# A change to a kernel

A Trainium2 kernel in Tile for eight cores. Each change is traced through the code before it is run; then its result is given, and at the end why.

## The inputs

From the reference program:

~~~python
kernel_name = 'mk_audio_tower_d1_tok_audfeat768_r4_da238d'
~~~

The reference program's inputs, by name, type and shape, before any split over the cores:

~~~text
x: bfloat16 [64, 256, 192]
L0_tok_W_w: bfloat16 [192, 192]
L0_tok_W_b: bfloat16 [192]
L0_tok_b: bfloat16 [192]
L0_tok_V_w: bfloat16 [1, 192]
L0_tok_V_b: bfloat16 [1]
L0_tok_P_w: bfloat16 [192, 192]
L0_tok_P_b: bfloat16 [192]
L0_attn_basis_w: bfloat16 [64, 192]
L0_attn_core: bfloat16 [64, 64]
L0_attn_head_residual: bfloat16 [12, 64, 64]
L0_attn_value_w: bfloat16 [192, 192]
L0_attn_value_b: bfloat16 [192]
L0_ffn_gate_weight: bfloat16 [8, 192]
L0_ffn_gate_bias: bfloat16 [8]
L0_ffn_w1: bfloat16 [8, 128, 192]
L0_ffn_w2: bfloat16 [8, 192, 128]
L0_ffn_w3: bfloat16 [8, 128, 192]
L0_ffn_sw1: bfloat16 [128, 192]
L0_ffn_sw2: bfloat16 [192, 128]
L0_ffn_sw3: bfloat16 [128, 192]
~~~

## The kernel

This version passes the check below.

~~~python
import concourse.bass as bass
import concourse.tile as tile
from concourse import mybir
from concourse.libnrt import (
    PhysicalAddress,
    get_dma_mask_from_physical,
    logical_to_physical_core_id,
)
F32 = mybir.dt.float32
BF = mybir.dt.bfloat16
FH = mybir.dt.float16
AF = mybir.ActivationFunctionType
OP = mybir.AluOpType
AX = mybir.AxisListType
NB = 8
P = 127
D = 192
NH = 12
E = 9
EPS = 1e-5
def input_shard_spec():
    every = ("core_a", "core_b", "hbm")
    return {
        "x": (every, None, None),
        "L0_ffn_w1": (every, None, None),
        "L0_ffn_w3": (every, None, None),
        "L0_ffn_w2": (every, None, None),
    }
def _gather_route(arm):
    me = arm.logical % 8
    dst = logical_to_physical_core_id(arm.logical - me, arm.node_id_4, trn_type="TRN2")
    src = logical_to_physical_core_id(arm.logical, arm.node_id_4, trn_type="TRN2")
    pa = PhysicalAddress.from_phys(dst)
    return me, pa.rid, pa.pnc, get_dma_mask_from_physical(src, dst)
def kernel(tc, ins, outs):
    nc = tc.nc
    out = outs[0][:]
    ins = {k: v[:] for k, v in ins.items()}
    with (
        tc.tile_pool(name="const", bufs=1) as cp,
        tc.tile_pool(name="work", bufs=2) as wp,
        tc.tile_pool(name="small", bufs=3) as sp,
        tc.tile_pool(name="ps", bufs=1, space=bass.MemoryType.PSUM) as ps,
    ):
        _body(tc, nc, ins, out, cp, wp, sp, ps)
def _body(tc, nc, ins, out, cp, wp, sp, ps):
    V, S, G, T, SY = nc.vector, nc.scalar, nc.gpsimd, nc.tensor, nc.sync
    nbufs = {"s": 4, "c": 2, "m": 2}
    def small(tag, dtype=F32):
        return ps.tile([128, 512] if dtype == F32 else [128, 1024], dtype, name=tag, tag=tag, bufs=nbufs[tag])
    x = ins["x"]
    xt = cp.tile([128, NB, 2, D], BF, name="xt")
    xs = cp.tile([128, NB, 2, D], BF, name="xs")
    W1 = cp.tile([128, 192], BF, name="W1")
    W1x = cp.tile([128, 192], BF, name="W1x")
    W2z = cp.tile([128, 192], BF, name="W2z")
    W2y = cp.tile([128, 192], BF, name="W2y")
    BDn = cp.tile([128, 128], BF, name="BDn")
    Ww = ins["L0_tok_W_w"]
    ident = cp.tile([128, 128], BF, name="ident")
    G.memset(ident[:], 0.0)
    G.affine_select(out=ident[:], in_=ident[:], compare_op=OP.not_equal, fill=1.0, base=0,
                    pattern=[[-1, 128]], channel_multiplier=1)
    idh = cp.tile([128, 128], FH, name="idh")
    G.tensor_copy(out=idh[:], in_=ident[:])
    V.memset(W2z[64:128, :], 0.0)
    V.memset(W2y[0:64, :], 0.0)
    S.dma_start(out=W1[:], in_=Ww[0:128, :])
    S.dma_start(out=W2z[0:64, :], in_=Ww[128:192, :])
    for b0, n in ((0, 2), (2, 2), (4, 4)):
        if b0 == 4:
            SY.dma_start(out=W2y[64:128, :], in_=Ww[128:192, :])
        SY.dma_start(out=xt[:, b0:b0 + n], in_=x[b0:b0 + n].rearrange("b (j l) f -> j b l f", l=2))
    vec = cp.tile([128, 2, 3], BF, name="vec")
    srcs = (ins["L0_tok_W_b"], ins["L0_tok_b"], ins["L0_tok_V_w"][0])
    for k in range(3):
        S.dma_start(out=vec[:, 0, k:k + 1], in_=srcs[k][0:128].unsqueeze(1))
    for k in range(3):
        for l in range(2):
            G.dma_start(out=vec[64 * l:64 * l + 64, 1, k:k + 1], in_=srcs[k][128:192].unsqueeze(1))
    vb_bc = cp.tile([128, 1], BF, name="vbb")
    G.dma_start(out=vb_bc[:], in_=ins["L0_tok_V_b"].partition_broadcast(128))
    bas = cp.tile([64, D], BF, name="bas")
    SY.dma_start(out=bas[:], in_=ins["L0_attn_basis_w"][:, :])
    val = cp.tile([96, 2, D], BF, name="val")
    SY.dma_start(out=val[:], in_=ins["L0_attn_value_w"].rearrange("(c p) f -> p c f", p=96))
    Paug = cp.tile([96, 2, 193], BF, name="Paug")
    SY.dma_start(out=Paug[:, :, 0:192], in_=ins["L0_tok_P_w"].rearrange("(c p) f -> p c f", p=96))
    SY.dma_start(out=Paug[:, :, 192:193], in_=ins["L0_tok_P_b"].rearrange("(c p one) -> p c one", p=96, one=1))
    core = cp.tile([64, 64], BF, name="core")
    SY.dma_start(out=core[:], in_=ins["L0_attn_core"][:, :])
    hr = cp.tile([64, NH, 64], BF, name="hr")
    SY.dma_start(out=hr[:], in_=ins["L0_attn_head_residual"].rearrange("h r s -> r h s"))
    for h in range(2):
        b0 = 4 * h
        SY.dma_start(out=xs[0:P, b0:b0 + 4],
                     in_=x[b0:b0 + 4, 2:256, :].rearrange("b (j l) f -> j b l f", l=2))
    vbias = cp.tile([128, D], BF, name="vbias")
    SY.dma_start(out=vbias[:], in_=ins["L0_attn_value_b"].partition_broadcast(128))
    gw = cp.tile([8, D], BF, name="gw")
    SY.dma_start(out=gw[:], in_=ins["L0_ffn_gate_weight"][:, :])
    gbias = cp.tile([128, 8], BF, name="gbias")
    SY.dma_start(out=gbias[:], in_=ins["L0_ffn_gate_bias"].partition_broadcast(128))
    w13 = cp.tile([128, 2, 2, D], BF, name="w13")
    w2n = cp.tile([96, 2, 2, 128], BF, name="w2n")
    for k, (n1, n3, n2) in enumerate((("L0_ffn_w1", "L0_ffn_w3", "L0_ffn_w2"), ("L0_ffn_sw1", "L0_ffn_sw3", "L0_ffn_sw2"))):
        a1, a3, a2 = ((ins[n][0] if k == 0 else ins[n]) for n in (n1, n3, n2))
        SY.dma_start(out=w13[:, k, 0, :], in_=a1)
        SY.dma_start(out=w13[:, k, 1, :], in_=a3)
        SY.dma_start(out=w2n[:, k], in_=a2.rearrange("(c p) i -> p c i", p=96))
    WT = cp.tile([128, 6, 128], BF, name="WT")
    WA, WB, BD = WT[:, 0:3], WT[:, 3:5], WT[:, 5]
    biasT = cp.tile([128, 2], F32, name="biasT")
    Vc = cp.tile([128, 3], BF, name="Vc")
    warm = cp.tile([128, 512], BF, name="warm")
    def fill(n):
        wps = small("m")
        for _ in range(n):
            T.matmul(wps[:], lhsT=warm[:, 0:128], rhs=warm[:], start=True, stop=True, skip_group_check=True)
    def prep_tok():
        V.memset(warm[:], 0.0)
        fill(8)
        V.memset(W1x[:], 0.0)
        V.memset(BDn[:], 0.0)
        V.memset(Vc[:], 0.0)
        V.tensor_copy(out=W1x[:, 64:128], in_=W1[:, 128:192])
    def prep_w():
        pw = small("m", BF)
        V.tensor_copy(out=BDn[0:64, 0:64], in_=W2z[0:64, 128:192])
        V.tensor_copy(out=BDn[64:128, 64:128], in_=W2y[64:128, 128:192])
        fill(1)
        for k, m in enumerate((W1[:, 0:128], W2z[:, 0:128], W2y[:, 0:128], W1x[:, 64:192], W1x[:, 0:128], BDn[:])):
            T.transpose(pw[:, 128 * k:128 * k + 128], m, ident[:])
        V.tensor_copy(out=WT[:].rearrange("p a n -> p (a n)"), in_=pw[:, 0:768])
    def prep_vec():
        V.tensor_tensor(out=biasT[:], in0=vec[:, :, 0], in1=vec[:, :, 1], op=OP.add)
    def prep_vc():
        V.tensor_copy(out=Vc[:, 0:1], in_=vec[:, 0, 2:3])
        for l in range(2):
            V.tensor_copy(out=Vc[64 * l:64 * l + 64, 1 + l:2 + l], in_=vec[64 * l:64 * l + 64, 1, 2:3])
    xTa = cp.tile([128, 2, 2, 512], BF, name="xTa")
    xTb = cp.tile([128, 2, 512], BF, name="xTb")
    A1 = cp.tile([128, 2, 2, 512], BF, name="A1")
    A2 = cp.tile([128, 2, 512], BF, name="A2")
    w = cp.tile([128, NB, 4], F32, name="w")
    B = cp.tile([128, NB, 4, P], FH, name="B")
    attT = cp.tile([128, 2, NB * P], FH, name="attT")
    G.memset(attT[96:97, 1, :], 1.0)
    xc = [wp.tile([128, 4, 2, 64], BF, name="xc", tag="xc") for _ in range(2)]
    def tok_x(h):
        for q in (0, 2):
            i = V.tensor_copy(out=xc[h][:, q:q + 2], in_=xt[:, 4 * h + q:4 * h + q + 2, :, 128:192])
        return i
    def tok_a(h):
        ta, tb = small("s", BF), small("s", BF)
        for q in range(4):
            T.transpose(tb[:, q * 128:q * 128 + 128], xt[:, 4 * h + q, 1, 0:128], ident[:])
        S.copy(out=xTb[:, h, :], in_=tb[:, 0:512])
        for q in range(4):
            T.transpose(ta[:, q * 128:q * 128 + 128], xt[:, 4 * h + q, 0, 0:128], ident[:])
            T.transpose(ta[:, 512 + q * 128:640 + q * 128], xc[h][:, q].rearrange("p l f -> p (l f)"), ident[:])
        return V.tensor_copy(out=xTa[:, h].rearrange("p l n -> p (l n)"), in_=ta[:])
    def tok_b(h):
        for l in range(2):
            a = small("s")
            T.matmul(a[:], lhsT=WA[:, 0, :], rhs=(xTb[:, h, :] if l else xTa[:, h, 0, :]), start=True, stop=False)
            T.matmul(a[:], lhsT=WB[:, l, :], rhs=xTa[:, h, 1, :], start=False, stop=True)
            S.activation(out=A1[:, h, l, :], in_=a[:], func=AF.Tanh, bias=biasT[:, 0:1])
        a2 = small("s")
        T.matmul(a2[:], lhsT=WA[:, 1, :], rhs=xTa[:, h, 0, :], start=True, stop=False)
        T.matmul(a2[:], lhsT=WA[:, 2, :], rhs=xTb[:, h, :], start=False, stop=False)
        T.matmul(a2[:], lhsT=BD[:], rhs=xTa[:, h, 1, :], start=False, stop=True)
        S.activation(out=A2[:, h], in_=a2[:], func=AF.Tanh, bias=biasT[:, 1:2])
    def tok_c(h):
        sc = small("c")
        for q in range(4):
            for s in range(2):
                c0 = q * 4 + 2 * s
                n0 = q * 128 + s
                T.matmul(sc[0:P, c0:c0 + 2], lhsT=A2[:, h, n0:n0 + P], rhs=Vc[:, 1:3], start=True, stop=False, skip_group_check=True)
                for l in range(2):
                    mm = T.matmul(sc[0:P, c0 + l:c0 + l + 1], lhsT=A1[:, h, l, n0:n0 + P], rhs=Vc[:, 0:1], start=False, stop=True, skip_group_check=True)
        return mm, sc
    def tok_s(h, sc):
        s4 = sp.tile([128, 4, 4], F32, name="s4")
        V.tensor_scalar(out=s4[0:P].rearrange("p a b -> p (a b)"), in0=sc[0:P, 0:16], scalar1=vb_bc[0:P], scalar2=None, op0=OP.add)
        mx = sp.tile([128, 4], F32, name="mx4")
        V.tensor_reduce(out=mx[0:P], in_=s4[0:P], axis=AX.X, op=OP.max)
        V.tensor_tensor(out=s4[0:P], in0=s4[0:P], in1=mx[0:P].unsqueeze(2).to_broadcast([P, 4, 4]), op=OP.subtract)
        e4 = sp.tile([128, 4, 4], F32, name="e4")
        S.activation(out=e4[0:P], in_=s4[0:P], func=AF.Exp)
        z4 = sp.tile([128, 4], F32, name="z4")
        V.tensor_reduce(out=z4[0:P], in_=e4[0:P], axis=AX.X, op=OP.add)
        r4 = sp.tile([128, 4], F32, name="r4")
        V.reciprocal(out=r4[0:P], in_=z4[0:P])
        V.tensor_tensor(out=w[0:P, 4 * h:4 * h + 4, :], in0=e4[0:P], in1=r4[0:P].unsqueeze(2).to_broadcast([P, 4, 4]), op=OP.mult)
        for q in range(4):
            b = 4 * h + q
            if q >= 2 and h == 0:
                V.tensor_tensor(out=B[0:P, b], in0=idh[0:P, 0:P].unsqueeze(1).to_broadcast([P, 4, P]),
                                in1=w[0:P, b, :].unsqueeze(2).to_broadcast([P, 4, P]), op=OP.mult)
                continue
            G.affine_select(out=B[0:P, b], in_=w[0:P, b, :].unsqueeze(2).to_broadcast([P, 4, P]),
                            compare_op=OP.is_equal, fill=0.0, base=0, pattern=[[0, 4], [-1, P]], channel_multiplier=1)
    def tok_d(h):
        at = [small("s"), small("s")]
        for q in range(4):
            b = 4 * h + q
            for c in range(2):
                for k in range(4):
                    src = (xt if k < 2 else xs)[0:P, b, k % 2, 96 * c:96 * c + 96]
                    mm = T.matmul(at[c][0:96, q * P:q * P + P], lhsT=src, rhs=B[0:P, b, k, :], start=(k == 0), stop=(k == 3))
        return at
    def tok_e(h, at):
        V.tensor_copy(out=attT[0:96, 0, h * 508:h * 508 + 508], in_=at[0][0:96, 0:508])
        S.copy(out=attT[0:96, 1, h * 508:h * 508 + 508], in_=at[1][0:96, 0:508])
    R = cp.tile([96, 2, 512], FH, name="R")
    Wall = cp.tile([128, 2, 512], FH, name="Wall")
    Mh = cp.tile([128, NH, 64], BF, name="Mh")
    basc = cp.tile([64, D], FH, name="basc")
    valc = cp.tile([96, 2, D], FH, name="valc")
    G.memset(R[:, :, 0:192], 0.0)
    for c in range(2):
        G.tensor_copy(out=R[:, c, 96 * c:96 * c + 96], in_=ident[0:96, 0:96])
    def prep_proj():
        bm = sp.tile([64, 1], F32, name="bm")
        V.tensor_reduce(out=bm[:], in_=bas[:], axis=AX.X, op=OP.add)
        V.tensor_scalar(out=bm[:], in0=bm[:], scalar1=1.0 / D, scalar2=None, op0=OP.mult)
        V.tensor_scalar(out=basc[:], in0=bas[:], scalar1=bm[:], scalar2=None, op0=OP.subtract)
        vm = sp.tile([96, 2], F32, name="vm")
        V.tensor_reduce(out=vm[:], in_=val[:], axis=AX.X, op=OP.add)
        V.tensor_scalar(out=vm[:], in0=vm[:], scalar1=1.0 / D, scalar2=None, op0=OP.mult)
        for c in range(2):
            V.tensor_scalar(out=valc[:, c, :], in0=val[:, c, :], scalar1=vm[:, c:c + 1], scalar2=None, op0=OP.subtract)
    def prep_r():
        rp = small("m", FH)
        for c in range(2):
            o = c * 256
            T.transpose(rp[0:96, o:o + 64], basc[:, 96 * c:96 * c + 96], idh[0:64, 0:64])
            for c2 in range(2):
                T.transpose(rp[0:96, o + 64 + 96 * c2:o + 160 + 96 * c2], valc[:, c2, 96 * c:96 * c + 96], idh[0:96, 0:96])
        rv = rp[0:96, 0:512].rearrange("p (c n) -> p c n", c=2)
        S.copy(out=R[:, :, 192:256], in_=rv[:, :, 0:64])
        S.copy(out=R[:, :, 256:512], in_=rv[:, :, 0:256])
    def prep_wall():
        for c in range(2):
            m = 96 if c == 0 else 97
            wq = small("m")
            for k in range(2):
                T.matmul(wq[0:m, :], lhsT=Paug[:, k, 96 * c:96 * c + m], rhs=R[:, k, :], start=(k == 0), stop=(k == 1))
            S.copy(out=Wall[0:m, c, :], in_=wq[0:m, :])
    hs = cp.tile([64, 64], F32, name="hs")
    def prep_hs():
        V.tensor_reduce(out=hs[:], in_=hr[:].rearrange("p h s -> p s h"), axis=AX.X, op=OP.add)
    def prep_head():
        G.memset(Mh[64:128], 0.0)
        cm = sp.tile([64, 64], F32, name="cm")
        V.tensor_tensor(out=cm[:], in0=core[:], in1=hs[:], op=OP.subtract)
        V.tensor_scalar(out=cm[:], in0=cm[:], scalar1=1.0 / (8 * NH), scalar2=None, op0=OP.mult)
        V.scalar_tensor_tensor(out=Mh[0:64], in0=hr[:], scalar=0.125, in1=cm[:].unsqueeze(1).to_broadcast([64, NH, 64]),
                               op0=OP.mult, op1=OP.add)
    hl = cp.tile([128, NB, 512], F32, name="hl")
    vaug = cp.tile([128, NB, NH, 17], BF, name="vaug")
    G.memset(vaug[:, :, :, 16:17], 1.0)
    latd = cp.tile([128, NB, 128], BF, name="latd")
    latEO = cp.tile([128, 2, NB * P], BF, name="latEO")
    G.memset(latEO[:], 0.0)
    Qs = cp.tile([128, 6, NB * P], BF, name="Qs")
    mhalf = cp.tile([128, 1], F32, name="mhalf")
    G.memset(mhalf[:], -0.5)
    def rstd_of(st, n):
        mv = sp.tile([128, 2], F32, name="mv")
        V.bn_aggr(out=mv[0:P], in_=st[0:P])
        rs = sp.tile([128, 1], F32, name="rs")
        ve = sp.tile([128, 1], F32, name="ve")
        V.tensor_scalar(out=ve[0:P], in0=mv[0:P, 1:2], scalar1=EPS, scalar2=None, op0=OP.add)
        G.tensor_tensor(out=rs[0:P], in0=ve[0:P], in1=mhalf[0:P], op=OP.pow)
        return mv, rs
    def proj_mm(h):
        for q in range(4):
            b = 4 * h + q
            pj = small("s")
            T.matmul(pj[0:P, :], lhsT=attT[0:96, 0, b * P:b * P + P], rhs=Wall[0:96, 0, :], start=True, stop=False)
            T.matmul(pj[0:P, :], lhsT=attT[0:97, 1, b * P:b * P + P], rhs=Wall[0:97, 1, :], start=False, stop=True)
            S.copy(out=hl[0:P, b, :], in_=pj[0:P, :])
    def proj_st(h):
        mv = sp.tile([128, 4, 2], F32, name="mvp")
        for q in range(4):
            b = 4 * h + q
            st = sp.tile([128, 6], F32, name="st")
            V.bn_stats(out=st[0:P], in_=hl[0:P, b, 0:192])
            V.bn_aggr(out=mv[0:P, q, :], in_=st[0:P])
        return mv
    def proj_rs(h, mv):
        ve = sp.tile([128, 4], F32, name="vep")
        rs = sp.tile([128, 4], F32, name="rsp")
        V.tensor_scalar(out=ve[0:P], in0=mv[0:P, :, 1], scalar1=EPS, scalar2=None, op0=OP.add)
        G.tensor_tensor(out=rs[0:P], in0=ve[0:P], in1=mhalf[0:P].to_broadcast([P, 4]), op=OP.pow)
        return rs
    def proj_ld(h, rs):
        for q in range(4):
            b = 4 * h + q
            V.tensor_scalar(out=latd[0:P, b, :], in0=hl[0:P, b, 192:320], scalar1=rs[0:P, q:q + 1], scalar2=None, op0=OP.mult)
    def proj_v(h, rs):
        for q in range(4):
            b = 4 * h + q
            V.scalar_tensor_tensor(out=vaug[0:P, b, :, 0:16], in0=hl[0:P, b, 320:512].rearrange("p (h e) -> p h e", h=NH),
                                   scalar=rs[0:P, q:q + 1], in1=vbias[0:P].rearrange("p (h e) -> p h e", h=NH), op0=OP.mult, op1=OP.add)
    def proj_lat(h):
        lt = small("c" if h == 0 else "m", BF)
        for q in range(4):
            T.transpose(lt[:, q * 128:q * 128 + P], latd[0:P, 4 * h + q, :], ident[0:P, 0:P])
        hh = slice(h * 508, h * 508 + 508)
        lv = lt[:, 0:512].rearrange("p (q n) -> p q n", q=4)[:, :, 0:P]
        V.tensor_copy(out=latEO[0:64, 0, hh].rearrange("p (q n) -> p q n", q=4), in_=lv[0:64])
        V.tensor_copy(out=latEO[64:128, 1, hh].rearrange("p (q n) -> p q n", q=4), in_=lv[64:128])
    def proj_q(h, prs):
        hh = slice(h * 508, h * 508 + 508)
        for pr in prs:
            qp = small("s" if h == 0 else "m")
            T.matmul(qp[:, 0:508], lhsT=Mh[:, 2 * pr:2 * pr + 2, :], rhs=latEO[:, 0, hh], start=True, stop=True)
            if pr % 2:
                S.copy(out=Qs[:, pr, hh], in_=qp[:, 0:508])
            else:
                V.tensor_copy(out=Qs[:, pr, hh], in_=qp[:, 0:508])
    h2 = cp.tile([128, NB, D], F32, name="h2")
    xn2 = cp.tile([128, NB, D], FH, name="xn2")
    exs, cxs = {}, {}
    def score(b, g):
        bs = slice(b * P, b * P + P)
        ex = wp.tile([128, 2, 381], BF, name="ex", bufs=4)
        for par in range(2):
            sT = small("s")
            T.matmul(sT[0:P, 0:381], lhsT=latEO[:, par, bs], rhs=Qs[:, 3 * g:3 * g + 3, bs], start=True, stop=True)
            S.activation(out=ex[0:P, par, :], in_=sT[0:P, 0:381], func=AF.Exp)
        exs[b, g] = ex
    def ctx(b, g):
        if g == 0:
            cxs[b] = small("c")
        cx, ex = cxs[b], exs.pop((b, g))
        for par in range(2):
            for u in range(3):
                hd = 2 * (3 * g + u) + par
                T.matmul(cx[0:P, hd * 17:hd * 17 + 17], lhsT=ex[0:P, par, u * P:u * P + P], rhs=vaug[0:P, b, hd, :],
                         start=True, stop=True, skip_group_check=True)
    def fin(b):
        cx = cxs.pop(b)
        cv = cx[0:P, 0:204].rearrange("p (h e) -> p h e", h=NH)
        rz = sp.tile([128, NH], F32, name="rz")
        V.reciprocal(out=rz[0:P], in_=cv[:, :, 16])
        cn = sp.tile([128, NH, 16], F32, name="cn")
        V.tensor_tensor(out=cn[0:P], in0=cv[:, :, 0:16], in1=rz[0:P].unsqueeze(2).to_broadcast([P, NH, 16]), op=OP.mult)
        G.tensor_tensor(out=h2[0:P, b, :], in0=cn[0:P].rearrange("p h e -> p (h e)"), in1=hl[0:P, b, 0:192], op=OP.add)
        if b % 2 == 0:
            return
        mv = sp.tile([128, 2, 2], F32, name="mv")
        for u in range(2):
            st = sp.tile([128, 6], F32, name="st")
            V.bn_stats(out=st[0:P], in_=h2[0:P, b - 1 + u, :])
            V.bn_aggr(out=mv[0:P, u, :], in_=st[0:P])
        ve = sp.tile([128, 2], F32, name="ve")
        V.tensor_scalar(out=ve[0:P], in0=mv[0:P, :, 1], scalar1=EPS, scalar2=None, op0=OP.add)
        rs = sp.tile([128, 2], F32, name="rs")
        G.tensor_tensor(out=rs[0:P], in0=ve[0:P], in1=mhalf[0:P].to_broadcast([P, 2]), op=OP.pow)
        for u in range(2):
            V.tensor_scalar(out=xn2[0:P, b - 1 + u, :], in0=h2[0:P, b - 1 + u, :], scalar1=mv[0:P, u, 0:1], scalar2=rs[0:P, u:u + 1],
                            op0=OP.subtract, op1=OP.mult)
    WF = 704
    wown = [cp.tile([128, WF], BF, name=f"wown{k}") for k in range(2)]
    wexp = cp.tile([128, 8, WF], BF, name="wexp")
    def w13T(e, wh, c):
        o = (wh * 2 + c) * 128
        return wexp[:, e, o:o + 128] if e < 8 else wown[1][:, o:o + 128]
    def w2T(e):
        return wexp[:, e, 512:704] if e < 8 else wown[1][:, 512:704]
    gT = cp.tile([96, 2, 8], BF, name="gT")
    def prep_gw():
        pg = small("m", BF)
        for c in range(2):
            T.transpose(pg[0:96, 8 * c:8 * c + 8], gw[:, 96 * c:96 * c + 96], ident[0:8, 0:8])
        V.tensor_copy(out=gT[:], in_=pg[0:96, 0:16].rearrange("p (c e) -> p c e", c=2))
    def pad_w():
        for k in range(2):
            G.memset(wown[k][96:128, 0:512], 0.0)
    def prep_w13(k):
        pt = small("m", BF)
        for wh in range(2):
            for c in range(2):
                o = (wh * 2 + c) * 128
                T.transpose(pt[0:96, o:o + 128], w13[:, k, wh, 96 * c:96 * c + 96], ident[:])
        for c in range(2):
            T.transpose(pt[:, 512 + 96 * c:608 + 96 * c], w2n[:, k, c, :], ident[0:96, 0:96])
        S.copy(out=wown[k][0:96, 0:512], in_=pt[0:96, 0:512])
        S.copy(out=wown[k][:, 512:704], in_=pt[:, 512:704])
    selb = cp.tile([128, 8], F32, name="selb")
    tie = cp.tile([128, 8], F32, name="tie")
    def prep_gate():
        for e in range(8):
            G.memset(tie[:, e:e + 1], -2e-7 * e)
        G.tensor_tensor(out=selb[:], in0=gbias[:], in1=tie[:], op=OP.add)
    cwT_d = nc.dram_tensor("cwT_d", [2, 32, P], BF)
    pieces = ((0, 4), (4, 3), (7, 1))
    stages = [nc.dram_tensor(f"stage{k}", [8, n, P, D], BF)[:] for k, (_, n) in enumerate(pieces)]
    osb = cp.tile([128, NB, D], BF, name="osb")
    cwb = cp.tile([128, 2, 4, 8, P], BF, name="cwb")
    def ffn_norm(h, res):
        xp = small("m", FH)
        for c in range(2):
            for q in range(4):
                T.transpose(xp[0:96, c * 512 + q * 128:c * 512 + q * 128 + P], xn2[0:P, 4 * h + q, 96 * c:96 * c + 96], idh[0:P, 0:P])
        xnT = xnTs[h]
        V.tensor_copy(out=xnT[0:96].rearrange("p c (q n) -> p c q n", q=4),
                      in_=xp[0:96, :].rearrange("p (c q n) -> p c q n", c=2, q=4)[:, :, :, 0:P])
        res.append(xnT)
        yield
        lg = small("m")
        for q in range(4):
            for c in range(2):
                T.matmul(lg[0:P, 8 * q:8 * q + 8], lhsT=xnT[0:96, c, q * P:q * P + P], rhs=gT[:, c, :], start=(c == 0), stop=(c == 1))
        th = sp.tile([128, 32], F32, name="th")
        S.activation(out=th[0:P], in_=lg[0:P, 0:32], func=AF.Tanh, scale=0.5)
        yield
        sg = sp.tile([128, 4, 8], F32, name="sg")
        V.tensor_scalar(out=sg[0:P].rearrange("p a b -> p (a b)"), in0=th[0:P], scalar1=0.5, scalar2=0.5, op0=OP.mult, op1=OP.add)
        sv = sp.tile([128, 4, 8], F32, name="sv")
        V.tensor_tensor(out=sv[0:P], in0=sg[0:P], in1=selb[0:P].unsqueeze(1).to_broadcast([P, 4, 8]), op=OP.add)
        gs = sp.tile([128, 4, 8], F32, name="gs")
        V.memset(gs[0:P, :, 4:8], -1e30)
        svp = sv[0:P].rearrange("p a (g k) -> p a g k", k=2)
        V.tensor_tensor(out=gs[0:P, :, 0:4], in0=svp[:, :, :, 0], in1=svp[:, :, :, 1], op=OP.add)
        m8 = sp.tile([128, 4, 8], F32, name="m8")
        for q in range(4):
            V.max(out=m8[0:P, q, :], in_=gs[0:P, q, :])
        gm = sp.tile([128, 4, 4], F32, name="gm")
        V.tensor_tensor(out=gm[0:P], in0=gs[0:P, :, 0:4], in1=m8[0:P, :, 1:2].to_broadcast([P, 4, 4]), op=OP.is_lt)
        ms = sp.tile([128, 4, 8], F32, name="ms")
        V.scalar_tensor_tensor(out=ms[0:P].rearrange("p a (g k) -> p (a g) k", k=2),
                               in0=gm[0:P].rearrange("p a g -> p (a g)").unsqueeze(2).to_broadcast([P, 16, 2]),
                               scalar=-1e30, in1=sv[0:P].rearrange("p a (g k) -> p (a g) k", k=2), op0=OP.mult, op1=OP.add)
        m9 = sp.tile([128, 4, 8], F32, name="m9")
        for q in range(4):
            V.max(out=m9[0:P, q, :], in_=ms[0:P, q, :])
        sel = sp.tile([128, 4, 8], F32, name="sel")
        V.tensor_tensor(out=sel[0:P], in0=ms[0:P], in1=m9[0:P, :, 1:2].to_broadcast([P, 4, 8]), op=OP.is_ge)
        V.tensor_tensor(out=sel[0:P], in0=sel[0:P], in1=sg[0:P], op=OP.mult)
        sm = sp.tile([128, 4], F32, name="sm")
        V.tensor_reduce(out=sm[0:P], in_=sel[0:P], axis=AX.X, op=OP.add)
        V.tensor_scalar(out=sm[0:P], in0=sm[0:P], scalar1=1e-6, scalar2=None, op0=OP.add)
        rc = sp.tile([128, 4], F32, name="rc")
        V.reciprocal(out=rc[0:P], in_=sm[0:P])
        cw = sp.tile([128, 4, 8], BF, name="cw")
        V.tensor_tensor(out=cw[0:P], in0=sel[0:P], in1=rc[0:P].unsqueeze(2).to_broadcast([P, 4, 8]), op=OP.mult)
        yield
        ct = small("m", BF)
        T.transpose(ct[0:32, 0:P], cw[0:P].rearrange("p a b -> p (a b)"), ident[0:P, 0:P])
        cs = sp.tile([32, P], BF, name="cs")
        V.tensor_copy(out=cs[:], in_=ct[0:32, 0:P])
        SY.dma_start(out=cwT_d[h], in_=cs[:])
        SY.dma_start(out=cwb[:, h].rearrange("p a e n -> p (a e n)"),
                     in_=cwT_d[h].rearrange("a n -> (a n)").partition_broadcast(128))
    xnTs = [cp.tile([128, 2, 508], FH, name=f"xnT{h}") for h in range(2)]
    def pad_x(h):
        G.memset(xnTs[h][96:128], 0.0)
    ggs = [cp.tile([128, E, 508], BF, name=f"gg{h}") for h in range(2)]
    def ffn_up(h, xnT, e):
        gg = ggs[h]
        hp = [small("s"), small("s")]
        for wh in range(2):
            for c in range(2):
                T.matmul(hp[wh][:, 0:508], lhsT=w13T(e, wh, c), rhs=xnT[:, c, :], start=(c == 0), stop=(c == 1))
        sl = wp.tile([128, 508], BF, name="sl", bufs=3)
        S.activation(out=sl[:], in_=hp[0][:, 0:508], func=AF.Silu)
        if e % 2:
            h3 = wp.tile([128, 508], BF, name="h3", bufs=3)
            S.copy(out=h3[:], in_=hp[1][:, 0:508])
            V.tensor_tensor(out=gg[:, e, :], in0=h3[:], in1=sl[:], op=OP.mult)
        else:
            V.tensor_tensor(out=gg[:, e, :], in0=hp[1][:, 0:508], in1=sl[:], op=OP.mult)
    def ffn_cw(h, e):
        g4 = ggs[h][:, e, :].rearrange("p (a n) -> p a n", a=4)
        V.tensor_tensor(out=g4, in0=g4, in1=cwb[:, h, :, e, :], op=OP.mult)
    def ffn_down(h):
        gg = ggs[h]
        for q0, nq in (((0, 2), (2, 2)) if h == 0 else ((0, 2), (2, 1), (3, 1))):
            y = small("c")
            for u in range(nq):
                q = q0 + u
                for i, e in enumerate([8, 0, 1, 2, 3, 4, 5, 6, 7]):
                    T.matmul(y[0:P, u * D:u * D + D], lhsT=gg[:, e, q * P:q * P + P], rhs=w2T(e), start=(i == 0), stop=(i == 8))
            b0 = 4 * h + q0
            V.tensor_tensor(out=osb[0:P, b0:b0 + nq].rearrange("p a d -> p (a d)"), in0=y[0:P, 0:nq * D],
                            in1=h2[0:P, b0:b0 + nq].rearrange("p a d -> p (a d)"), op=OP.add)
    ov = out.rearrange("(r b) p d -> r p b d", b=NB)
    def send(cc, k):
        b0, n_b = pieces[k]
        stage = stages[k]
        hb = slice(b0, b0 + n_b)
        for arm in tc.SwitchCoreId([mybir.EngineType.Pool, mybir.EngineType.SP], n=256):
            me, rid, pnc, mask = _gather_route(arm)
            if me == 0:
                n = 0
                for r in range(1, 8):
                    src = logical_to_physical_core_id(arm.logical + r, arm.node_id_4, trn_type="TRN2")
                    n += bin(get_dma_mask_from_physical(src, int(arm) % 128)).count("1")
                cc.wait_entry_barrier(synchronizes=[stage])
                cc.wait_inc(cc.sems[k], n, acquire=[stage])
                of = out.rearrange("(r b) p d -> r b (p d)", b=NB)
                sf = stage.rearrange("r b p d -> r b (p d)")
                SY.dma_start(out=of[1:8, hb].rearrange("r b n -> r (b n)").rearrange("r (u n) -> r u n", u=16),
                            in_=sf[1:8].rearrange("r b n -> r (b n)").rearrange("r (u n) -> r u n", u=16))
            else:
                cc.remote_dma(stage[me].rearrange("b p d -> p b d"), osb[0:P, hb, :], remote_sem=cc.sems[k],
                              pid=pnc, routing_id=rid, dma_engine_mask=mask)
        SY.dma_start(out=ov[0, :, hb], in_=osb[0:P, hb])
    with tc.manual_schedule(engines={mybir.EngineType.PE, mybir.EngineType.DVE, mybir.EngineType.Activation, mybir.EngineType.Pool}):
        prep_tok()
        tok_x(0)
        prep_w()
        tok_a(0)
        prep_vec()
        fill(2)
        tok_x(1)
        prep_vc()
        tok_b(0)
        prep_proj()
        tok_a(1)
        prep_r()
        mm, sc_0 = tok_c(0)
        tok_s(0, sc_0)
        pad_w()
        tok_b(1)
        prep_hs()
        prep_wall()
        mm, sc_1 = tok_c(1)
        at_0 = tok_d(0)
        prep_w13(0)
        tok_s(1, sc_1)
        tok_e(0, at_0)
        proj_mm(0)
        prep_head()
        mv_0 = proj_st(0)
        rs_0 = proj_rs(0, mv_0)
        at_1 = tok_d(1)
        tok_e(1, at_1)
        prep_gw()
        proj_ld(0, rs_0)
        proj_lat(0)
        proj_q(0, range(6))
        proj_mm(1)
        prep_w13(1)
        mv_1 = proj_st(1)
        rs_1 = proj_rs(1, mv_1)
        proj_v(0, rs_0)
        proj_ld(1, rs_1)
        pad_x(0)
        pad_x(1)
    prep_gate()
    with tc.collective(replica_groups=[list(range(8))], shared_outs=[wexp[:], *stages], sems=4) as cc:
        cc.remote_dma_broadcast_einops(wexp[:], wown[0][:], remote_sem=cc.sems[3], repeat="R p f -> S p R f")
        xn_0, xn_1 = [], []
        n0, n1 = ffn_norm(0, xn_0), ffn_norm(1, xn_1)
        extra = {0: lambda: proj_lat(1), 2: lambda: proj_q(1, range(3)),
                 4: lambda: proj_q(1, range(3, 6)), 6: lambda: proj_v(1, rs_1),
                 9: lambda: cc.wait_inc(cc.sems[3], 16, acquire=[wexp[:]]),
                 11: lambda: next(n0), 13: lambda: next(n0)}
        with tc.manual_schedule(engines={mybir.EngineType.PE}):
            items = [(b, g) for b in range(NB) for g in range(2)]
            score(*items[0])
            score(*items[1])
            for i, (b, g) in enumerate(items):
                if i in extra:
                    extra[i]()
                if i + 2 < 16:
                    score(*items[i + 2])
                ctx(b, g)
                if g == 1:
                    fin(b)
            with tc.high_priority():
                next(n0)
            for e in (8, 0, 1, 2):
                ffn_up(0, xn_0[0], e)
            next(n1)
            ffn_up(0, xn_0[0], 3)
            with tc.high_priority():
                next(n0, None)
            next(n1)
            ffn_up(0, xn_0[0], 4)
            with tc.high_priority():
                next(n1)
            for e in (5, 6, 7):
                ffn_up(0, xn_0[0], e)
            for e in range(8):
                ffn_cw(0, e)
            ffn_up(1, xn_1[0], 8)
            with tc.high_priority():
                next(n1, None)
            ffn_up(1, xn_1[0], 0)
            ffn_up(1, xn_1[0], 1)
            ffn_down(0)
            send(cc, 0)
            for e in range(2, 8):
                ffn_up(1, xn_1[0], e)
                ffn_cw(1, e - 2)
            ffn_cw(1, 6)
            ffn_cw(1, 7)
            ffn_down(1)
        for k in range(1, 3):
            send(cc, k)
~~~

## The check

Each version is built for the chip and then run in the instruction-level simulator with its race detector on. The run must end, and the outputs must be finite and agree with the reference within bounds. A version can fail by a data race, a semaphore race, a deadlock, NaN or inf, wrong values, a read of memory that it has not written, or a refusal by the build. The simulator fills memory that was never written with NaN and refuses most reads of bytes that still belong to an earlier tile. Tile gives a tile its slot at its first write; tiles of one tag take their slots in the order in which the code first writes them, while other ready work may be reordered; a deadlock over slots is found when the kernel is built.

## Change 1, to the kernel above

~~~diff
--- before.py
+++ after.py
@@ -219,6 +219,7 @@
     Mh = cp.tile([128, NH, 64], BF, name="Mh")
     basc = cp.tile([64, D], FH, name="basc")
     valc = cp.tile([96, 2, D], FH, name="valc")
+    G.memset(Mh[64:128], 0.0)
     G.memset(R[:, :, 0:192], 0.0)
     for c in range(2):
         G.tensor_copy(out=R[:, c, 96 * c:96 * c + 96], in_=ident[0:96, 0:96])
@@ -253,7 +254,6 @@
     def prep_hs():
         V.tensor_reduce(out=hs[:], in_=hr[:].rearrange("p h s -> p s h"), axis=AX.X, op=OP.add)
     def prep_head():
-        G.memset(Mh[64:128], 0.0)
         cm = sp.tile([64, 64], F32, name="cm")
         V.tensor_tensor(out=cm[:], in0=core[:], in1=hs[:], op=OP.subtract)
         V.tensor_scalar(out=cm[:], in0=cm[:], scalar1=1.0 / (8 * NH), scalar2=None, op0=OP.mult)
@@ -276,36 +276,40 @@
         V.tensor_scalar(out=ve[0:P], in0=mv[0:P, 1:2], scalar1=EPS, scalar2=None, op0=OP.add)
         G.tensor_tensor(out=rs[0:P], in0=ve[0:P], in1=mhalf[0:P], op=OP.pow)
         return mv, rs
-    def proj_mm(h):
-        for q in range(4):
+    def proj_mm(h, qs=range(4), tag="s", ev=None):
+        for q in qs:
             b = 4 * h + q
-            pj = small("s")
+            pj = small(tag)
             T.matmul(pj[0:P, :], lhsT=attT[0:96, 0, b * P:b * P + P], rhs=Wall[0:96, 0, :], start=True, stop=False)
             T.matmul(pj[0:P, :], lhsT=attT[0:97, 1, b * P:b * P + P], rhs=Wall[0:97, 1, :], start=False, stop=True)
-            S.copy(out=hl[0:P, b, :], in_=pj[0:P, :])
-    def proj_st(h):
-        mv = sp.tile([128, 4, 2], F32, name="mvp")
-        for q in range(4):
-            b = 4 * h + q
-            st = sp.tile([128, 6], F32, name="st")
-            V.bn_stats(out=st[0:P], in_=hl[0:P, b, 0:192])
-            V.bn_aggr(out=mv[0:P, q, :], in_=st[0:P])
-        return mv
-    def proj_rs(h, mv):
-        ve = sp.tile([128, 4], F32, name="vep")
-        rs = sp.tile([128, 4], F32, name="rsp")
-        V.tensor_scalar(out=ve[0:P], in0=mv[0:P, :, 1], scalar1=EPS, scalar2=None, op0=OP.add)
-        G.tensor_tensor(out=rs[0:P], in0=ve[0:P], in1=mhalf[0:P].to_broadcast([P, 4]), op=OP.pow)
-        return rs
-    def proj_ld(h, rs):
-        for q in range(4):
-            b = 4 * h + q
-            V.tensor_scalar(out=latd[0:P, b, :], in0=hl[0:P, b, 192:320], scalar1=rs[0:P, q:q + 1], scalar2=None, op0=OP.mult)
-    def proj_v(h, rs):
-        for q in range(4):
-            b = 4 * h + q
-            V.scalar_tensor_tensor(out=vaug[0:P, b, :, 0:16], in0=hl[0:P, b, 320:512].rearrange("p (h e) -> p h e", h=NH),
-                                   scalar=rs[0:P, q:q + 1], in1=vbias[0:P].rearrange("p (h e) -> p h e", h=NH), op0=OP.mult, op1=OP.add)
+            if ev == "V":
+                V.tensor_copy(out=hl[0:P, b, :], in_=pj[0:P, :])
+            else:
+                S.copy(out=hl[0:P, b, :], in_=pj[0:P, :])
+    mvp = cp.tile([128, NB, 2], F32, name="mvp")
+    vep = cp.tile([128, NB], F32, name="vep")
+    rsp = cp.tile([128, NB], F32, name="rsp")
+    def proj_st(b):
+        st = sp.tile([128, 6], F32, name="st")
+        V.bn_stats(out=st[0:P], in_=hl[0:P, b, 0:192])
+        V.bn_aggr(out=mvp[0:P, b, :], in_=st[0:P])
+    def proj_rs(b0):
+        bs = slice(b0, b0 + 2)
+        V.tensor_scalar(out=vep[0:P, bs], in0=mvp[0:P, bs, 1], scalar1=EPS, scalar2=None, op0=OP.add)
+        G.tensor_tensor(out=rsp[0:P, bs], in0=vep[0:P, bs], in1=mhalf[0:P].to_broadcast([P, 2]), op=OP.pow)
+    def proj_ld(b, eng):
+        eng.tensor_scalar(out=latd[0:P, b, :], in0=hl[0:P, b, 192:320], scalar1=rsp[0:P, b:b + 1], scalar2=None, op0=OP.mult)
+    vtmp = cp.tile([128, D], F32, name="vtmp")
+    def proj_v(b, eng):
+        o = vaug[0:P, b, :, 0:16]
+        i = hl[0:P, b, 320:512].rearrange("p (h e) -> p h e", h=NH)
+        if eng is V:
+            V.scalar_tensor_tensor(out=o, in0=i, scalar=rsp[0:P, b:b + 1], in1=vbias[0:P].rearrange("p (h e) -> p h e", h=NH),
+                                   op0=OP.mult, op1=OP.add)
+        else:
+            G.tensor_scalar(out=vtmp[0:P], in0=hl[0:P, b, 320:512], scalar1=rsp[0:P, b:b + 1], scalar2=None, op0=OP.mult)
+            G.tensor_tensor(out=o, in0=vtmp[0:P].rearrange("p (h e) -> p h e", h=NH),
+                            in1=vbias[0:P].rearrange("p (h e) -> p h e", h=NH), op=OP.add)
     def proj_lat(h):
         lt = small("c" if h == 0 else "m", BF)
         for q in range(4):
@@ -334,6 +338,40 @@
             T.matmul(sT[0:P, 0:381], lhsT=latEO[:, par, bs], rhs=Qs[:, 3 * g:3 * g + 3, bs], start=True, stop=True)
             S.activation(out=ex[0:P, par, :], in_=sT[0:P, 0:381], func=AF.Exp)
         exs[b, g] = ex
+    def score_max(b, g):
+        bs = slice(b * P, b * P + P)
+        ex = wp.tile([128, 2, 381], BF, name="ex", bufs=4)
+        for par in range(2):
+            sc = small("s")
+            for u in range(3):
+                T.matmul(sc[0:P, u * P:u * P + P], lhsT=Qs[:, 3 * g + u, bs], rhs=latEO[:, par, bs], start=True, stop=True,
+                         skip_group_check=True)
+            sv = sc[0:P, 0:381].rearrange("p (u m) -> p u m", u=3)
+            mx = sp.tile([128, 3], F32, name="gmx", bufs=1)
+            V.tensor_reduce(out=mx[0:P], in_=sv, axis=AX.X, op=OP.max)
+            df = sp.tile([128, 3, P], F32, name="gdf", bufs=1)
+            V.tensor_tensor(out=df[0:P], in0=sv, in1=mx[0:P].unsqueeze(2).to_broadcast([P, 3, P]), op=OP.subtract)
+            pe = sp.tile([128, 3, P], BF, name="gpe", bufs=1)
+            S.activation(out=pe[0:P], in_=df[0:P], func=AF.Exp)
+            pt = small("m", BF)
+            for u in range(3):
+                T.transpose(pt[0:P, u * 128:u * 128 + P], pe[0:P, u, :], ident[0:P, 0:P])
+            V.tensor_copy(out=ex[0:P, par, :].rearrange("p (u n) -> p u n", u=3),
+                          in_=pt[0:P, 0:384].rearrange("p (u n) -> p u n", u=3)[:, :, 0:P])
+        exs[b, g] = ex
+    rzs = cp.tile([128, NB, NH], F32, name="rzs")
+    ones = cp.tile([128, 1], BF, name="ones")
+    G.memset(ones[:], 1.0)
+    flag = cp.tile([1, 1], mybir.dt.int32, name="flag")
+    def guard():
+        cl = sp.tile([128, NB * NH], F32, name="cl", bufs=1)
+        rv = rzs[0:P].rearrange("p b h -> p (b h)")
+        V.tensor_scalar(out=cl[0:P], in0=rv, scalar1=1e-25, scalar2=1e25, op0=OP.max, op1=OP.min)
+        bad = sp.tile([128, NB * NH], BF, name="bad", bufs=1)
+        V.tensor_tensor(out=bad[0:P], in0=cl[0:P], in1=rv, op=OP.not_equal)
+        cnt = small("m")
+        T.matmul(cnt[0:1, 0:NB * NH], lhsT=ones[0:P], rhs=bad[0:P], start=True, stop=True)
+        V.tensor_reduce(out=flag[:], in_=cnt[0:1, 0:NB * NH], axis=AX.X, op=OP.max)
     def ctx(b, g):
         if g == 0:
             cxs[b] = small("c")
@@ -343,28 +381,26 @@
                 hd = 2 * (3 * g + u) + par
                 T.matmul(cx[0:P, hd * 17:hd * 17 + 17], lhsT=ex[0:P, par, u * P:u * P + P], rhs=vaug[0:P, b, hd, :],
                          start=True, stop=True, skip_group_check=True)
-    def fin(b):
+    def fin_a(b):
         cx = cxs.pop(b)
         cv = cx[0:P, 0:204].rearrange("p (h e) -> p h e", h=NH)
-        rz = sp.tile([128, NH], F32, name="rz")
+        rz = rzs[:, b, :]
         V.reciprocal(out=rz[0:P], in_=cv[:, :, 16])
         cn = sp.tile([128, NH, 16], F32, name="cn")
         V.tensor_tensor(out=cn[0:P], in0=cv[:, :, 0:16], in1=rz[0:P].unsqueeze(2).to_broadcast([P, NH, 16]), op=OP.mult)
         G.tensor_tensor(out=h2[0:P, b, :], in0=cn[0:P].rearrange("p h e -> p (h e)"), in1=hl[0:P, b, 0:192], op=OP.add)
-        if b % 2 == 0:
-            return
-        mv = sp.tile([128, 2, 2], F32, name="mv")
-        for u in range(2):
-            st = sp.tile([128, 6], F32, name="st")
-            V.bn_stats(out=st[0:P], in_=h2[0:P, b - 1 + u, :])
-            V.bn_aggr(out=mv[0:P, u, :], in_=st[0:P])
-        ve = sp.tile([128, 2], F32, name="ve")
-        V.tensor_scalar(out=ve[0:P], in0=mv[0:P, :, 1], scalar1=EPS, scalar2=None, op0=OP.add)
-        rs = sp.tile([128, 2], F32, name="rs")
-        G.tensor_tensor(out=rs[0:P], in0=ve[0:P], in1=mhalf[0:P].to_broadcast([P, 2]), op=OP.pow)
-        for u in range(2):
-            V.tensor_scalar(out=xn2[0:P, b - 1 + u, :], in0=h2[0:P, b - 1 + u, :], scalar1=mv[0:P, u, 0:1], scalar2=rs[0:P, u:u + 1],
-                            op0=OP.subtract, op1=OP.mult)
+    mv2 = cp.tile([128, NB, 2], F32, name="mv2")
+    ve2 = cp.tile([128, NB], F32, name="ve2")
+    rs2 = cp.tile([128, NB], F32, name="rs2")
+    def fin_b(b):
+        st = sp.tile([128, 6], F32, name="st")
+        V.bn_stats(out=st[0:P], in_=h2[0:P, b, :])
+        V.bn_aggr(out=mv2[0:P, b, :], in_=st[0:P])
+        V.tensor_scalar(out=ve2[0:P, b:b + 1], in0=mv2[0:P, b, 1:2], scalar1=EPS, scalar2=None, op0=OP.add)
+        G.tensor_tensor(out=rs2[0:P, b:b + 1], in0=ve2[0:P, b:b + 1], in1=mhalf[0:P], op=OP.pow)
+    def fin_c(b):
+        V.tensor_scalar(out=xn2[0:P, b, :], in0=h2[0:P, b, :], scalar1=mv2[0:P, b, 0:1], scalar2=rs2[0:P, b:b + 1],
+                        op0=OP.subtract, op1=OP.mult)
     WF = 704
     wown = [cp.tile([128, WF], BF, name=f"wown{k}") for k in range(2)]
     wexp = cp.tile([128, 8, WF], BF, name="wexp")
@@ -390,6 +426,8 @@
                 T.transpose(pt[0:96, o:o + 128], w13[:, k, wh, 96 * c:96 * c + 96], ident[:])
         for c in range(2):
             T.transpose(pt[:, 512 + 96 * c:608 + 96 * c], w2n[:, k, c, :], ident[0:96, 0:96])
+        return pt
+    def prep_w13_ev(k, pt):
         S.copy(out=wown[k][0:96, 0:512], in_=pt[0:96, 0:512])
         S.copy(out=wown[k][:, 512:704], in_=pt[:, 512:704])
     selb = cp.tile([128, 8], F32, name="selb")
@@ -431,6 +469,7 @@
         m8 = sp.tile([128, 4, 8], F32, name="m8")
         for q in range(4):
             V.max(out=m8[0:P, q, :], in_=gs[0:P, q, :])
+        yield
         gm = sp.tile([128, 4, 4], F32, name="gm")
         V.tensor_tensor(out=gm[0:P], in0=gs[0:P, :, 0:4], in1=m8[0:P, :, 1:2].to_broadcast([P, 4, 4]), op=OP.is_lt)
         ms = sp.tile([128, 4, 8], F32, name="ms")
@@ -479,17 +518,16 @@
     def ffn_cw(h, e):
         g4 = ggs[h][:, e, :].rearrange("p (a n) -> p a n", a=4)
         V.tensor_tensor(out=g4, in0=g4, in1=cwb[:, h, :, e, :], op=OP.mult)
-    def ffn_down(h):
+    def ffn_down(h, q0, nq):
         gg = ggs[h]
-        for q0, nq in (((0, 2), (2, 2)) if h == 0 else ((0, 2), (2, 1), (3, 1))):
-            y = small("c")
-            for u in range(nq):
-                q = q0 + u
-                for i, e in enumerate([8, 0, 1, 2, 3, 4, 5, 6, 7]):
-                    T.matmul(y[0:P, u * D:u * D + D], lhsT=gg[:, e, q * P:q * P + P], rhs=w2T(e), start=(i == 0), stop=(i == 8))
-            b0 = 4 * h + q0
-            V.tensor_tensor(out=osb[0:P, b0:b0 + nq].rearrange("p a d -> p (a d)"), in0=y[0:P, 0:nq * D],
-                            in1=h2[0:P, b0:b0 + nq].rearrange("p a d -> p (a d)"), op=OP.add)
+        y = small("c")
+        for u in range(nq):
+            q = q0 + u
+            for i, e in enumerate([8, 0, 1, 2, 3, 4, 5, 6, 7]):
+                T.matmul(y[0:P, u * D:u * D + D], lhsT=gg[:, e, q * P:q * P + P], rhs=w2T(e), start=(i == 0), stop=(i == 8))
+        b0 = 4 * h + q0
+        V.tensor_tensor(out=osb[0:P, b0:b0 + nq].rearrange("p a d -> p (a d)"), in0=y[0:P, 0:nq * D],
+                        in1=h2[0:P, b0:b0 + nq].rearrange("p a d -> p (a d)"), op=OP.add)
     ov = out.rearrange("(r b) p d -> r p b d", b=NB)
     def send(cc, k):
         b0, n_b = pieces[k]
@@ -512,7 +550,25 @@
                 cc.remote_dma(stage[me].rearrange("b p d -> p b d"), osb[0:P, hb, :], remote_sem=cc.sems[k],
                               pid=pnc, routing_id=rid, dma_engine_mask=mask)
         SY.dma_start(out=ov[0, :, hb], in_=osb[0:P, hb])
-    with tc.manual_schedule(engines={mybir.EngineType.PE, mybir.EngineType.DVE, mybir.EngineType.Activation, mybir.EngineType.Pool}):
+    def redo():
+        for b in range(NB):
+            for g in range(2):
+                score_max(b, g)
+                ctx(b, g)
+            fin_a(b)
+            fin_b(b)
+            fin_c(b)
+        for h in range(2):
+            xn = []
+            for _ in ffn_norm(h, xn):
+                pass
+            for e in EO if h == 0 else EO[:2]:
+                ffn_up(h, xn[0], e)
+                if h == 0 and e < 8:
+                    ffn_cw(h, e)
+    EO = (8, 0, 1, 2, 3, 4, 5, 6, 7)
+    four = {mybir.EngineType.PE, mybir.EngineType.DVE, mybir.EngineType.Activation, mybir.EngineType.Pool}
+    with tc.manual_schedule(engines=four):
         prep_tok()
         tok_x(0)
         prep_w()
@@ -528,81 +584,114 @@
         mm, sc_0 = tok_c(0)
         tok_s(0, sc_0)
         pad_w()
+        pad_x(0)
         tok_b(1)
         prep_hs()
+        prep_head()
         prep_wall()
         mm, sc_1 = tok_c(1)
         at_0 = tok_d(0)
-        prep_w13(0)
         tok_s(1, sc_1)
         tok_e(0, at_0)
+        pt0 = prep_w13(0)
         proj_mm(0)
-        prep_head()
-        mv_0 = proj_st(0)
-        rs_0 = proj_rs(0, mv_0)
+        for b in range(4):
+            proj_st(b)
+            if b % 2:
+                proj_rs(b - 1)
         at_1 = tok_d(1)
+        prep_w13_ev(0, pt0)
         tok_e(1, at_1)
+        pt1 = prep_w13(1)
+        for b in range(4):
+            proj_ld(b, V)
+        pad_x(1)
+        proj_lat(0)
+        prep_w13_ev(1, pt1)
+        proj_q(0, range(6))
         prep_gw()
-        proj_ld(0, rs_0)
-        proj_lat(0)
-        proj_q(0, range(6))
-        proj_mm(1)
-        prep_w13(1)
-        mv_1 = proj_st(1)
-        rs_1 = proj_rs(1, mv_1)
-        proj_v(0, rs_0)
-        proj_ld(1, rs_1)
-        pad_x(0)
-        pad_x(1)
     prep_gate()
     with tc.collective(replica_groups=[list(range(8))], shared_outs=[wexp[:], *stages], sems=4) as cc:
         cc.remote_dma_broadcast_einops(wexp[:], wown[0][:], remote_sem=cc.sems[3], repeat="R p f -> S p R f")
         xn_0, xn_1 = [], []
         n0, n1 = ffn_norm(0, xn_0), ffn_norm(1, xn_1)
-        extra = {0: lambda: proj_lat(1), 2: lambda: proj_q(1, range(3)),
-                 4: lambda: proj_q(1, range(3, 6)), 6: lambda: proj_v(1, rs_1),
-                 9: lambda: cc.wait_inc(cc.sems[3], 16, acquire=[wexp[:]]),
-                 11: lambda: next(n0), 13: lambda: next(n0)}
-        with tc.manual_schedule(engines={mybir.EngineType.PE}):
+        with tc.manual_schedule(engines=four):
             items = [(b, g) for b in range(NB) for g in range(2)]
+            proj_mm(1, [0], "m")
             score(*items[0])
+            proj_mm(1, [1], "m", "V")
             score(*items[1])
+            proj_v(0, V)
+            proj_st(4)
+            proj_v(1, V)
+            proj_st(5)
+            proj_rs(4)
+            proj_v(2, G)
+            proj_v(3, G)
+            pre = {0: lambda: proj_mm(1, [2], "m", "V"), 1: lambda: proj_mm(1, [3], "m", "V"),
+                   4: lambda: (proj_lat(1), proj_q(1, [0, 1])), 5: lambda: proj_q(1, [2, 3]), 6: lambda: proj_q(1, [4, 5]),
+                   10: lambda: next(n0), 11: lambda: next(n0), 12: lambda: next(n0), 13: lambda: next(n0), 15: lambda: next(n0, None)}
+            post = {0: lambda: proj_st(6), 1: lambda: (proj_st(7), proj_rs(6), proj_ld(4, V), proj_ld(5, V)),
+                    2: lambda: (proj_ld(6, V), proj_ld(7, V)),
+                    4: lambda: (proj_v(4, G), proj_v(5, G)), 6: lambda: (proj_v(6, G), proj_v(7, G)),
+                    13: lambda: cc.wait_inc(cc.sems[3], 16, acquire=[wexp[:]])}
             for i, (b, g) in enumerate(items):
-                if i in extra:
-                    extra[i]()
+                if i in pre:
+                    pre[i]()
                 if i + 2 < 16:
                     score(*items[i + 2])
                 ctx(b, g)
-                if g == 1:
-                    fin(b)
-            with tc.high_priority():
-                next(n0)
-            for e in (8, 0, 1, 2):
-                ffn_up(0, xn_0[0], e)
+                if i in post:
+                    post[i]()
+                if g == 0 and b > 0:
+                    fin_a(b - 1)
+                    if b > 1:
+                        fin_c(b - 2)
+                if g == 1 and b > 0:
+                    fin_b(b - 1)
+            ffn_up(0, xn_0[0], 8)
+            fin_a(7)
+            fin_c(6)
+            ffn_up(0, xn_0[0], 0)
+            ffn_cw(0, 0)
+            fin_b(7)
+            ffn_up(0, xn_0[0], 1)
+            ffn_cw(0, 1)
+            fin_c(7)
+            guard()
+            ffn_up(0, xn_0[0], 2)
             next(n1)
+            ffn_cw(0, 2)
             ffn_up(0, xn_0[0], 3)
-            with tc.high_priority():
-                next(n0, None)
             next(n1)
+            ffn_cw(0, 3)
             ffn_up(0, xn_0[0], 4)
-            with tc.high_priority():
-                next(n1)
-            for e in (5, 6, 7):
-                ffn_up(0, xn_0[0], e)
-            for e in range(8):
-                ffn_cw(0, e)
+            next(n1)
+            ffn_cw(0, 4)
+            ffn_up(0, xn_0[0], 5)
+            next(n1)
+            ffn_cw(0, 5)
+            ffn_up(0, xn_0[0], 6)
+            ffn_cw(0, 6)
+            ffn_up(0, xn_0[0], 7)
+            ffn_cw(0, 7)
+            next(n1, None)
             ffn_up(1, xn_1[0], 8)
-            with tc.high_priority():
-                next(n1, None)
             ffn_up(1, xn_1[0], 0)
+            bad = nc.values_load(flag[0:1, 0:1], min_val=0, max_val=128)
+            with tc.If(bad > 0):
+                redo()
+            ffn_down(0, 0, 2)
             ffn_up(1, xn_1[0], 1)
-            ffn_down(0)
+            ffn_down(0, 2, 2)
             send(cc, 0)
+            ffn_cw(1, 0)
+            ffn_cw(1, 1)
             for e in range(2, 8):
                 ffn_up(1, xn_1[0], e)
-                ffn_cw(1, e - 2)
-            ffn_cw(1, 6)
-            ffn_cw(1, 7)
-            ffn_down(1)
+                ffn_cw(1, e)
+            ffn_down(1, 0, 2)
+            ffn_down(1, 2, 1)
+            ffn_down(1, 3, 1)
         for k in range(1, 3):
             send(cc, k)
~~~

### Trace

1. The hunks in order.
 - `G.memset(Mh[64:128], 0.0)` moves from `prep_head` up to the setup code.
 - `proj_mm` gains `qs`, `tag`, `ev`, so it can use PSUM tag "s" or "m" and evacuate on Vector. `mvp`, `vep`, `rsp` become const tiles indexed by b. `proj_st`, `proj_rs`, `proj_ld` and `proj_v` work per b or per pair, and `vtmp` is new.
 - New: `score_max`, `rzs`, `ones`, `flag`, `guard` (tags "s", "m", and `sp` tags with `bufs=1`).
 - `fin` is split into `fin_a` (h2), `fin_b` (statistics, `rs2`) and `fin_c` (writes `xn2`).
 - `prep_w13` is split into transposes and evacuation, which holds an "m" slot longer.
 - `ffn_norm` gains one `yield` after `m8`.
 - `ffn_down` takes `q0, nq`.
 - New `redo`, run inside a `tc.If`.
 - The schedule is rewritten: four engines are in manual order in the collective block, with `pre` and `post` tables.

2. `Mh`. The memset covers partitions 64 to 127 and `prep_head` writes 0 to 63. Both come before `proj_q(0, range(6))`, and `prep_hs()` still precedes `prep_head()`. Closed.

3. Is the longer hold of `pt0` and `pt1` a slot deadlock? Tag "m" has 2 slots. `pt0` is taken by `prep_w13(0)`; then `proj_mm(0)` and `tok_d(1)` use "s" only, and `prep_w13_ev(0, pt0)` frees it. `pt1` takes the other slot; `proj_lat(0)` uses "c" because h is 0, and `proj_q(0, ...)` uses "s". `prep_w13_ev(1, pt1)` comes before `prep_gw()` takes an "m". In each case the freeing copy stands earlier in the code than the second later request. Closed.

4. Projection statistics. For h = 0, `proj_st(0)`, `proj_st(1)`, then `proj_rs(0)` fill `rsp[0:P, 0:2]`; b = 3 gives `proj_rs(2)`. `proj_ld(b, V)` follows for 0 to 3. For h = 1, `proj_mm(1, [0])` and `[1]` write `hl` b = 4, 5, then `proj_st(4)`, `proj_st(5)`, `proj_rs(4)`. `pre[0]` and `pre[1]` write `hl` b = 6, 7; `post[0]` and `post[1]` run `proj_st(6)`, `proj_st(7)`, `proj_rs(6)`. `proj_ld(4)` to `proj_ld(7)` finish at `post[2]`, and `proj_lat(1)` is at `pre[4]`. Written before read.

5. Does a score or context read ahead of its operand? `score(*items[8])`, which is b = 4, g = 0, is issued at i = 6 and needs `Qs` pairs 0 to 2 of h = 1. `proj_q(1, [0, 1])` is at `pre[4]` and `[2, 3]` at `pre[5]`. Pairs 4 and 5 are at `pre[6]`, before `score(4, 1)` at i = 7. `vaug` for b = 0 to 3 is written before the loop, b = 4, 5 at `post[4]` and b = 6, 7 at `post[6]`. `ctx(4, 0)` is at i = 8. Closed.

6. Could "c" jam? `ctx(b, 0)` at i = 2b takes a slot and `fin_a(b - 1)` stands right after it. At i = 4, `ctx(2, 0)` needs the slot of b = 0, whose `fin_a(0)` was emitted at i = 2. Two slots are enough. `ex` has 4 slots with scores running two items ahead, so at most three are live. Closed.

7. The order of `fin_a`, `fin_b`, `fin_c` against the generator. The loop has `if i in pre: pre[i]()` first, then score and ctx, and near its end:
 `if g == 0 and b > 0: fin_a(b - 1)`, with `if b > 1: fin_c(b - 2)`, and `if g == 1 and b > 0: fin_b(b - 1)`.
 The item index is i = 2b + g, so `fin_c(k)` is emitted at i = 2(k + 2):
 - `fin_c(0)` at i = 4
 - `fin_c(1)` at i = 6
 - `fin_c(2)` at i = 8
 - `fin_c(3)` at i = 10, in the tail of that trip.

8. When does `ffn_norm(0, ...)` read `xn2`? Its first `next` runs to the first `yield` and includes `T.transpose(xp[0:96, ...], xn2[0:P, 4 * h + q, 96 * c:96 * c + 96], idh[0:P, 0:P])` for q = 0 to 3, so it reads `xn2` b = 0, 1, 2, 3. The table has `10: lambda: next(n0)` in `pre`, at the head of trip 10. Is b = 3 written by then? At the end of trip 9, `fin_b(3)` has just been emitted; `fin_c` has reached only b = 2, at trip 8. `fin_c(3)` is emitted later in trip 10, after `pre[10]` and after `ctx(5, 0)`.

9. Could something else have written `xn2[:, 3, :]`? `xn2` is a `cp` tile with one slot, and its only writer is the `V.tensor_scalar` in `fin_c`. No memset covers it, and `redo()` stands much later. Could scheduling move `fin_c(3)` ahead of the transpose? Tile derives dependencies from the order of the traced accesses: the transpose is traced first, so the later write becomes a write after read and waits for the transpose. PE and Vector are moreover both under `manual_schedule(engines=four)`. The transpose of b = 3 therefore reads bytes that nothing has written on any schedule, on all eight cores. In the earlier version `fin(3)` ran at i = 7 and the first `next(n0)` was at `extra[11]`, so that order was sound.

10. What follows from the read? The simulator holds NaN there. The transpose carries it into `xp`, then `xnT` columns of q = 3, the gate and the expert inputs. Is it caught as the unwritten read or as a NaN downstream? The read itself is the first event, before any arithmetic on it.

11. The same check for h = 1: `next(n1)` comes after `ffn_up(0, xn_0[0], 2)`, while `fin_c(6)` and `fin_c(7)` are emitted beforehand. Sound.

12. Remaining places. `ffn_norm(0)` now has four yields; `pre` 10 to 13 use four and `pre[15]` finishes it, so `cwb` for h = 0 is written before `ffn_cw(0, 0)`. n1 has four `next` calls and a final one before `ffn_cw(1, 0)`. `cc.wait_inc` at `post[13]` precedes `ffn_up(0, ..., 0)`, the first reader of `wexp`; expert 8 uses `wown[1]`.

13. `guard`: `rzs[0:P]` is complete after `fin_a(7)`. The matmul has `ones` as [127, 1] and `bad` as [127, 96], with `start=True`, and the count is at most 127, under `max_val=128`. The `tensor_reduce` reads PSUM fp32 and writes int32 in SBUF; the Trainium skill's PSUM page lets Vector read PSUM, and the narrow-write rule concerns PSUM outputs only. How `values_load` is checked lies in unprinted code. Gpsimd work in `proj_v(b, G)` reads `hl`, `rsp`, `vbias` and `vtmp`, all SBUF, so the rule that GpSimd cannot touch PSUM is kept.

14. Weighing. The slot counts, the per-b statistics and the `If` show no fault on the printed lines. The transpose at `pre[10]` reads `xn2` for b = 3 one step before `fin_c(3)` writes it, in code order, and nothing else writes it. This is certain on every schedule and independent of the data. The forecast is a read of never-written memory, with NaN as its downstream form.

Verdict before the run: it reads memory that it has not written, or goes out of bounds (chance of passing: 3 in 100).

### Result

The version produced NaN or inf.

~~~text
concourse.bass_interp.WorkerFailure: Worker process crashed during simulation: 1 (exit code 1), 2 (exit code 1), 3 (exit code 1), 4 (exit code 1), 5 (exit code 1), 6 (exit code 1), 7 (exit code 1), 8 (exit code 1)
Worker 1 raised bass_rust.NonfiniteError: m_873 has 24384 nan elements, 25%
(The other workers' errors are in this exception's `raised`, and on stderr.)
~~~

## Trying a fix

Steps 8 and 9 of the trace found this fault. The 24384 NaN elements of `m_873` equal 96 × 2 × 127, one q block in both halves of the transposed `xn2`. That is a quarter of the four blocks, as the printed 25% says.

~~~diff
--- before.py
+++ after.py
@@ -631,5 +631,5 @@
             pre = {0: lambda: proj_mm(1, [2], "m", "V"), 1: lambda: proj_mm(1, [3], "m", "V"),
                    4: lambda: (proj_lat(1), proj_q(1, [0, 1])), 5: lambda: proj_q(1, [2, 3]), 6: lambda: proj_q(1, [4, 5]),
-                   10: lambda: next(n0), 11: lambda: next(n0), 12: lambda: next(n0), 13: lambda: next(n0), 15: lambda: next(n0, None)}
+                   11: lambda: next(n0), 12: lambda: next(n0), 13: lambda: next(n0), 14: lambda: next(n0), 15: lambda: next(n0, None)}
             post = {0: lambda: proj_st(6), 1: lambda: (proj_st(7), proj_rs(6), proj_ld(4, V), proj_ld(5, V)),
                     2: lambda: (proj_ld(6, V), proj_ld(7, V)),
~~~

`fin_c(3)` stands in trip 10, so the transposes of the first `next(n0)` in trip 11 read four written blocks. Trips 11 to 14 take the four yields and trip 15 finishes, still before `ffn_up(0, xn_0[0], 8)` and `ffn_cw(0, 0)`. Each "m" tile is read out in the segment that takes it or before the next request. The remaining risk is a fault in the `If` or in the sends that the NaN stopped short of. Chance of passing: 84 in 100.

The patched version passed the check.

The run confirms that with `fin_c(3)` ahead of the first `next(n0)` the program ends with values in bounds in the simulator; the patched version was not run on a chip. The patch cures the fault: it puts the write of b = 3 before its read in code order, and from that order Tile makes the transpose wait for the write. It gives up the one-trip earlier start of `ffn_norm(0, ...)` and the free trip 14 before its last part. The entry of `n1` already stands after `fin_c(7)`. The pass likely says little of `redo()`, whose branch needs a `bad` entry.

## Why change 1 failed

The deciding rule comes from Tile's tracking: a dependency follows the order in which the code issues accesses, so a write traced after a read can only wait behind it. Before the change `fin(3)` wrote `xn2` for b = 2 and 3 in trip 7, and the first `next(n0)` stood at `extra[11]`.

On a chip, this would do harm: `xnT` for b = 3 would be built from whatever SBUF held, and only `redo()` under `tc.If(bad > 0)` would rebuild it (not run).

The trace in hindsight. The cause was right, but the forecast named the wrong first report. Steps 7 to 9 decided it, by the trip and the place within it.

Step 10 is false: "The read itself is the first event". The run reported a `NonfiniteError`, not a refused read, and its count also fits the data after the transposes. Step 14 repeats this with "The forecast is a read of never-written memory".

The patched version, one edit away, shows that steps 3, 6 and 13 hide no fault that the check meets; step 13's `values_load` rested on unprinted code.

To carry over. When a change splits a producer into stages spread over loop trips and moves a consumer's entry in a per-trip table, compute the trip and the place within it of the last write, and check that the consumer's first read comes later. This simulator can report such a read of unwritten SBUF as NaN, possibly an instruction or two downstream.
